# A change to a kernel

A Trainium2 kernel in raw Bass. Each change is traced through the code before it is run; then its result is given, and at the end why.

## The inputs

From the reference program:

~~~python
kernel_name = 'mk_flamingo_gated_d1_seqx_r4_3d1105'
~~~

The reference program's inputs, by name, type and shape:

~~~text
x: float32 [2, 512, 1024]
ctx_4096: float32 [2, 1024, 1024]
g_xattn: float32 [1]
g_ffn: float32 [1]
L0_xattn_x1_scale: float32 [1]
L0_xattn_x1_zp: float32 [1]
L0_xattn_x2_scale: float32 [1]
L0_xattn_x2_zp: float32 [1]
L0_ffn_W_gate: float32 [1024, 8]
L0_ffn_b_gate: float32 [8]
L0_ffn_W_e: float32 [8, 1024, 1024]
L0_ffn_b_e: float32 [8, 1024]
~~~

## The kernel

This version passes the check below. Parts that the changes do not touch are left out, as marked.

~~~python
import concourse.bass as bass
from concourse import mybir
from contextlib import ExitStack
def flamingo_gated_moe(nc, x, ctx_kv, small, W_gate, W_e, b_e, out):
    f32, f32r, bf16, f16 = mybir.dt.float32, mybir.dt.float32r, mybir.dt.bfloat16, mybir.dt.float16
    i32, u32, u8 = mybir.dt.int32, mybir.dt.uint32, mybir.dt.uint8
    ALU, ACT = mybir.AluOpType, mybir.ActivationFunctionType
    AX = mybir.AxisListType
    P = 128
    B, S, D = x.shape
    E = W_e.shape[0]
    KT = D // P
    NT = B * S // P
# ... lines 14 to 20 stand in the diff
    EPS = 1e-5
    WSZ = KT * D
    NCH = 4
    CK = KT // NCH
    CW = WSZ // NCH
    x_t = x.rearrange("b (n p) d -> (b n) p d", p=P)
    out_rows = out.rearrange("b s d -> (b s) d")
    out_t = out.rearrange("b (n p) d -> (b n) p d", p=P)
    ctx_t = ctx_kv.rearrange("b (k p) d -> (b k) p d", p=P)
    w_t = W_e.rearrange("e p k h -> p e k h")
    y_dram = nc.dram_tensor("y_scratch", (NT * P, D), f32, kind="Internal").ap()
    y_t = y_dram.rearrange("(n p) d -> n p d", p=P)
    NQ = 4
    QD = D // NQ
    QP = P // NQ
    y_quarters = y_dram.rearrange("t (q d) -> (t q) d", q=NQ)
    ctx = ExitStack()
    with ctx:
        def sb(name, shape, dt):
            return ctx.enter_context(nc.sbuf_tensor(name, shape, dt))
        def sem(name):
            return ctx.enter_context(nc.semaphore(name))
        KB = 1024
        arena = sb("arena", [P, 200 * KB], u8)
        base = nc.sbuf_base - 200 * KB
        def at(name, shape, dt, off):
            return nc.alloc_sbuf_tensor_at(name, shape, dt, offset=base + off)
        WHI, WLO, STG, YT, GB, RES, BIA = 0, 64 * KB, 128 * KB, 160 * KB, 176 * KB, 184 * KB, 192 * KB
        w_hi = at("w_hi", [P, 2 * WSZ], f32r, WHI)
        w_lo = at("w_lo", [P, 2 * WSZ], f32r, WLO)
        stage = at("stage", [P, KT, D], f32, STG)
        yT_hi = [at(f"yT_hi{q}", [P, KT, P], f32r, YT + 4 * KB * q) for q in range(2)]
        yT_lo = [at(f"yT_lo{q}", [P, KT, P], f32r, YT + 8 * KB + 4 * KB * q) for q in range(2)]
        y_rows = [at(f"y_rows{q}", [P, D], f32, GB + 4 * KB * q) for q in range(2)]
        res = [at(f"res{q}", [P, D], f32, RES + 4 * KB * q) for q in range(2)]
        bias = at("bias", [P, 2 * D], f32, BIA)
        xt = at("xt", [P, NT, D], f32, WHI + 32 * KB)
        q1T = at("q1T", [P, NT, KT, P], bf16, WLO + 16 * KB)
# ... lines 59 to 65 stand in the diff
        u8c = at("u8c", [P, 4, D], u8, RES)
        ident_b = sb("ident_b", [P, P], bf16)
        ident_f = sb("ident_f", [P, P], f32)
        ones_b = at("ones_b", [P, P], bf16, YT + 8 * KB)
        before = at("before", [P, P], bf16, YT + 8 * KB + 256)
        iota_f = at("iota_f", [P, 32], f32, YT + 8 * KB + 512)
        wg = at("wg", [P, KT, E], f32, YT + 10 * KB)
        tri = at("tri", [P, E + 1, E], f32, YT + 10 * KB + 256)
        iota_pe = at("iota_pe", [P, P, E], bf16, WLO + 32 * KB)
# ... lines 75 to 80 stand in the diff
        par = sb("par", [P, 6 + E], f32)
        bg = par[:, 6:6 + E]
        drv = sb("drv", [P, 16], f32)
        INV1, INV2, D1, D2, C1, C1D1, C1D2, C1KDD, C2, TX, TF, R1, R2, V1, V2, V3 = range(16)
# ... lines 85 to 87 left out
        def dv(c):
            return drv[:, c:c + 1]
# ... lines 90 to 93 left out
        lnv = sb("lnv", [P, 2, 6, NT], f32)
        STD, RST, T1, T2, AA, BB = range(6)
        rsum = sb("rsum", [P, NT], f32)
        lg = sb("lg", [P, TPB, E], f32)
        rank = sb("rank", [P, TPB, E], f32)
        sel = sb("sel", [P, NT + 1, E], bf16)
# ... lines 100 to 104 left out
        pL = sb("pL", [P, NT, E], bf16)
# ... lines 106 to 109 left out
        sv = at("sv", [P, 6, NS], f32, RES + 5 * KB)
        tokens = sb("tokens", [P, E * SPE], f32)
        tok_abs = sb("tok_abs", [P, E * SPE], f16)
# ... lines 113 to 122 stand in the diff
        ps = [ctx.enter_context(nc.psum_tensor(f"ps{i}", [P, HB * 512], f32)) for i in range(2)]
        ps_q = ctx.enter_context(nc.psum_tensor("ps_q", [P, KT, P], bf16))
        ps_y = ctx.enter_context(nc.psum_tensor("ps_y", [P, KT, P], f32))
        ps_s = ctx.enter_context(nc.psum_tensor("ps_s", [P, 512], f32))
        ps_c = ps_s[:, NT + NT * E:]
        ps_g = ps_q[:, :, :].rearrange("p k c -> p (k c)").bitcast(f32)
        ps_o = ps_s[:, :].bitcast(bf16).rearrange("p (k c) -> p k c", c=P)
# ... lines 130 to 138 stand in the diff
        s_ctx = [sem(f"ctx_landed{i}") for i in range(CB)]
        s_w = [sem(f"w_landed{c}") for c in range(NCH)]
        s_bias = [sem(f"bias_landed{q}") for q in range(2)]
# ... lines 142 to 164 left out
        s_att = sem("attn_in_psum")
        s_xn = sem("x_new_ready")
        s_rp = sem("rowsums_in_psum")
# ... lines 168 to 175 stand in the diff
        s_lg = sem("logits_read")
        s_sel = sem("selection_ready")
        s_cnt = sem("counts_in_psum")
        s_pos = sem("positions_read")
# ... lines 180 to 185 stand in the diff
        s_idx = sem("indices_ready")
        s_qidx = sem("quarter_indices_ready")
        s_col = sem("columns_ready")
        s_tab = sem("schedule_ready")
        s_hi = sem("w_hi_done")
# ... lines 191 to 197 stand in the diff
        s_el = sem("slot_yT_lo_ready")
        s_mm = sem("slot_matmuls_done")
        s_free = sem("slot_psum_free")
        s_post = sem("slot_result_ready")
        s_sc = sem("slot_scattered")
# ... lines 203 to 228 left out
        def wait_q1(eng, i):
            if i in POOL_Q1:
                eng.wait_ge(s_q1p, POOL_Q1.index(i) + 1)
            else:
                eng.wait_ge(s_q1, DVE_Q1.index(i) + 1)
        def wait_y(eng, i):
            eng.wait_ge(s_y, i + 1)
# ... lines 236 to 243 stand in the diff
            return n_used
        def entry(eng, field, slot, hi, lo=0):
            return eng.value_load(tab[0:1, bass.ds(slot + field, 1)], min_val=lo, max_val=hi)
        def settle(eng):
            eng.sem_inc(s_settled, 1)
        @block.sync
        def _(sp):
# ... lines 251 to 256 left out
            def load_w0(c):
                wait_quantised_ctx(sp, KT + 2 * c + 1)
                sp.dma_start(stage[:, CK * c:CK * (c + 1), :], w_t[:, 0, CK * c:CK * (c + 1), :]).then_inc(s_w[c], 16)
            def load_w1(c):
                sp.wait_ge(s_lo, c + 1)
                sp.dma_start(stage[:, CK * c:CK * (c + 1), :], w_t[:, 1, CK * c:CK * (c + 1), :]).then_inc(s_w[c], 16)
            def load_bias(e):
# ... lines 264 to 272 stand in the diff
            for k in (0, 1):
                load_ctx(k)
# ... lines 275 to 287 left out
            for i in range(2):
                store_y(i)
                load_w1(i)
            for i in range(2, TPB):
# ... lines 292 to 306 stand in the diff
                    settle(sp)
                    sp.wait_ge(s_lo, n * NCH - NCH + c + 1)
                    sp.dma_start(stage[:, CK * c:CK * (c + 1), :],
                                 w_t[:, bass.ds(n, 1), CK * c:CK * (c + 1), :].rearrange("p e k h -> p (e k) h")
                                 ).then_inc(s_w[c], 16)
                sp.wait_ge(s_post, entry(sp, BAS - 1, n, MAX_SLOTS, lo=1))
                settle(sp)
                for q in range(2):
                    with sp.If((n & 1) == q):
                        sp.dma_start(bias[:, q * D:(q + 1) * D],
# ... lines 317 to 322 stand in the diff
            pool.memset(ident_f[:, :], 0.0)
            pool.memset(ones_b[:, :], 1.0)
# ... lines 325 to 355 left out
            def link(ins):
                n_steps[0] += 1
                ins.then_inc(s_pp, 1)
                pool.wait_ge(s_pp, n_steps[0])
# ... lines 360 to 398 left out
            pool.wait_ge(s_att, TPB)
            pool.iota(iota_pe[:, :, :], [[1, P], [0, E]], base=0, channel_multiplier=0,
# ... lines 401 to 448 stand in the diff
            def quantise_ctx(k):
                act.wait_ge(s_ctx[k % CB], 16 * (k // CB + 1))
                if k >= 4:
                    wait_centred_ctx(act, k - 4)
                act.activation(u8c[:, k % 4, :], stage[:, k % CB, :], ACT.Identity, scale=dv(INV2),
                               bias=par[:, 3:4]).then_inc(s_uc, 1)
            def std(which, i, n, count):
                act.wait_ge(s_var[which], count)
                act.activation(lnv[:, which, STD, i:i + n], mv[:, which, i:i + n, 1], ACT.Sqrt,
                               bias=eps[:, :]).then_inc(s_std[which], 1)
            def keep_q1T(i):
                act.wait_ge(s_qt, i + 1)
                act.activation(q1T[:, i, :, :], (ps_o if i in (1, 3, 5) else ps_q)[:, :, :], ACT.Copy).then_inc(s_qe, 1)
            def keep_colsum_hi(b):
                act.wait_ge(s_cp, b + 1)
# ... lines 464 to 473 stand in the diff
                if i in YT_AFTER_GATE:
                    act.wait_ge(s_gate, YT_AFTER_GATE[i] + 1)
                act.activation(yT[YT_HOME[i]][:, :, :], ps_y[:, :, :], ACT.Copy).then_inc(s_ye, 1)
            def split_hi0(c):
# ... lines 478 to 483 stand in the diff
                    wait_q1(act, i - 2)
                act.activation(u8x[:, i % 2, :], xt[:, i, :], ACT.Identity, scale=lnv[:, 0, AA, i:i + 1],
                               bias=lnv[:, 0, BB, i:i + 1]).then_inc(s_xq, 1)
# ... lines 487 to 547 left out
            keep_yT(5)
            std(1, 7, 1, 6)
# ... lines 550 to 593 stand in the diff
        def _(dve):
            n_steps = [0]
            def link(ins):
                n_steps[0] += 1
                ins.then_inc(s_v, 1)
                dve.wait_ge(s_v, n_steps[0])
# ... lines 600 to 660 left out
            def read_rowsums(b):
                dve.wait_ge(s_rp, b + 1)
                dve.tensor_scalar(rsum[:, b * TPB:(b + 1) * TPB], rows_in[b],
                                  dv(C1D2), dv(C1KDD), ALU.mult, ALU.add).then_inc(s_rs, 1)
# ... lines 665 to 683 left out
            def sign(g):
                a, e = GROUPS[g]
                n = e - a
                r = slice(a, e)
                u = lambda t: t[:, 0:n, :]
                link(dve.tensor_scalar(u(flip), sel[:, r, :], -2.0, 1.0, ALU.mult, ALU.add))
                dve.tensor_tensor(sgn[:, r, :], u(flip), tok1[:, r].unsqueeze(2).to_broadcast([P, n, E]), ALU.mult)
                link(dve.scalar_tensor_tensor(u(nback), u(rank), float(TOPK),
                                              back[:, r].unsqueeze(2).to_broadcast([P, n, E]), ALU.is_ge, ALU.mult))
            def positions(g):
                a, e = GROUPS[g]
                r = slice(a, e)
                u = lambda t: t[:, 0:e - a, :]
                dve.wait_ge(s_cnt, g + 1)
                dve.tensor_tensor(u(pos), u(nback), ps_c[:, a * E:e * E].rearrange("p (i e) -> p i e", e=E),
                                  ALU.add).then_inc(s_pos, 1)
                dve.wait_ge(s_pos, g + 1)
                link(dve.tensor_scalar(pH[:, r, :], u(pos), 1.0 / P, -0.498, ALU.mult, ALU.add))
                link(dve.scalar_tensor_tensor(pL[:, r, :], pH[:, r, :], -float(P), u(pos), ALU.mult, ALU.add))
            def slot_matrix(g):
                a, e = GROUPS[g]
                r = slice(a * E, e * E)
                per_slot = lambda t: t[:, a:e, :].rearrange("p i e -> p (i e)").unsqueeze(2).to_broadcast([P, (e - a) * E, SPE])
                link(dve.tensor_tensor(cmp[:, r, :], per_slot(pH),
                                       iota_f[:, 0:SPE].unsqueeze(1).to_broadcast([P, (e - a) * E, SPE]), ALU.is_equal))
                dve.tensor_tensor(R[:, r, :], cmp[:, r, :], per_slot(sgn), ALU.mult).then_inc(s_R, 1)
            def make_onehot(i):
                dve.tensor_tensor(onehot[i][:, :, :], pL[:, i, :].unsqueeze(1).to_broadcast([P, P, E]),
                                  iota_pe[:, :, :], ALU.is_equal).then_inc(s_oh, 1)
# ... lines 713 to 720 stand in the diff
                dve.tensor_tensor(w_lo[:, dst], stage[:, CK * c:CK * (c + 1), :].rearrange("p k h -> p (k h)"),
                                  w_hi[:, dst].bitcast(f32), ALU.subtract).then_inc(s_lo, 1)
# ... lines 723 to 768 left out
            select(0)
            scales(1, 6, 1, 5)
# ... lines 771 to 809 stand in the diff
            ends = base_[:, 1:E].unsqueeze(1).to_broadcast([P, NS, E - 1])
            starts = base_[:, 0:E - 1].unsqueeze(1).to_broadcast([P, NS, E - 1])
            per_expert = lambda a: a.unsqueeze(1).to_broadcast([P, NS, E - 1])
            link(dve.tensor_tensor(sc[:, 0], slot_no, ends, ALU.is_ge))
# ... lines 814 to 868 stand in the diff
            pe.wait_ge(s_const, 1)
            def keep_clock(n, into):
                for _ in range(n):
                    pe.matmul(into, ident_b[:, :], fill[:, :], start=True, stop=True)
# ... lines 873 to 906 left out
            def transpose_y(i):
                wait_y(pe, i)
                if i == 0:
                    pe.wait_ge(s_rs, 1)
# ... lines 911 to 917 stand in the diff
                    pe.wait_ge(s_qe, i + 1)
                    for k in range(KT):
                        last = pe.matmul(rows_in[b][:, i % TPB:i % TPB + 1], q1T[:, i, k, :], ones_b[:, 0:1],
                                         start=(k == 0), stop=(k == KT - 1))
                last.then_inc(s_rp, 1)
            def gate(i):
                if i == 0:
                    pe.wait_ge(s_wg, 16)
# ... lines 926 to 935 stand in the diff
                                     start=(k == 0), stop=(k == KT - 1))
                last.then_inc(s_gate, 1)
            def counts(g):
                first, end = GROUPS[g]
                if end == NT:
                    end = NT + 1
                pe.wait_ge(s_sel, g + 1)
                if g:
                    pe.wait_ge(s_pos, g)
                cols = lambda a: ps_c[:, a * E:end * E].rearrange("p (i e) -> p i e", e=E)
                pe.matmul(cols(first), before[:, :], sel[:, first:end, :], start=True, stop=False)
                for j in range(min(end - 1, NT)):
                    a = max(first, j + 1)
# ... lines 949 to 954 stand in the diff
                    pe.wait_ge(s_oh, i + 1)
                    for e in range(E):
                        last = pe.matmul(ps_i[:, e * SPE:(e + 1) * SPE], onehot[i][:, :, e], R[:, i * E + e, :],
                                         start=False, stop=(i == NT - 1 and e == E - 1))
                if end == NT:
                    last.then_inc(s_idx_ps, 1)
# ... lines 961 to 1029 left out
            attend_quarters(7, 0, 2)
            transpose_y(4)
# ... lines 1032 to 1072 stand in the diff
                    if k % CK == 0:
                        pe.wait_ge(s_lo, expert * NCH + (k // CK + 1))
# ... lines 1075 to 1107 left out
    got = tuple(r.results[0][f"out_{i}_dram"] for i in range(len(_OUTS)))
    return got[0]
~~~

## The check

Each version is built for the chip and then run in the instruction-level simulator with its race detector on. The run must end, and the outputs must be finite and agree with the reference within bounds. A version can fail by a data race, a semaphore race, a deadlock, NaN or inf, wrong values, a read of memory that it has not written, or a refusal by the build. The simulator fills memory that was never written with NaN and refuses most reads of bytes that still belong to an earlier tile. The race detector takes semaphore waits and drains, with what follows from them, as order. Queue order serves between TensorE's matmuls and transposes, except in the row-tile case below; on another engine it does not order a compute instruction's write after an earlier compute instruction's read, whatever the distance. It also counts as data races, when nothing orders them, two engines on one PSUM bank and 32-partition quadrant, reads included; two matmuls from different row tiles of one tiling mode into one bank and quadrant; and two Pool instructions in which different Q7 cores both read or both write the same 16 partitions, the cores being counted from each operand's start partition. A wait on an engine's compute instruction covers its earlier compute instructions. Most reads of SBUF or PSUM bytes last written under another tensor's name are refused, padding included.

## Change 1, to the kernel above

~~~diff
--- before.py
+++ after.py
@@ -14,7 +14,7 @@
     TPB = S // P
     HB = D // 512
     TOPK = 2
-    MAX_SLOTS = (TOPK * NT * P - E) // P + E
+    MAX_SLOTS = (TOPK * NT * P - E) // P + E + 1
     SPE = B * S // P
     NS = MAX_SLOTS + 4
     QMID = 128.0
@@ -59,7 +59,10 @@
         q2 = at("q2", [P, B * KT, D], bf16, WLO + 32 * KB)
         q1 = at("q1", [P, 4, D], bf16, BIA)
         yT = [at(f"yT{q}", [P, KT, P], f32, (YT, YT + 4 * KB, WLO + 40 * KB, WLO + 44 * KB)[q]) for q in range(4)]
-        y = [at(f"y{q}", [P, D], f32, GB + 4 * KB * q) for q in range(2)]
+        NY = 3
+        y = [at(f"y{q}", [P, D], f32, (GB, GB + 4 * KB, RES + 4 * KB)[q]) for q in range(NY)]
+        yE_hi = at("yE_hi", [P, KT, P], f32r, WLO + 56 * KB)
+        yE_lo = at("yE_lo", [P, KT, P], f32r, WLO + 60 * KB)
         CB = KT
         cs = at("cs", [P, B, D], bf16, YT + 12 * KB)
         u8x = at("u8x", [P, 2, D], u8, WLO + 14 * KB)
@@ -75,6 +78,7 @@
         pw = at("pw", [P, 4, TPB, E, E], bf16, WLO + 34 * KB)
         cmp = at("cmp", [P, NT * E, SPE], f16, WLO + 36 * KB)
         R = at("R", [P, NT * E, SPE], f16, WLO + 37 * KB)
+        oh_first = [at(f"oh_first{b}", [P, TPB, P], bf16, WLO + 38 * KB + KB * b) for b in range(B)]
         onehot = [at(f"onehot{i}", [P, P, E], bf16, WLO + 40 * KB + 2 * KB * i) for i in range(NT)]
         tok1 = sb("tok1", [P, NT], f32)
         back = sb("back", [P, NT], f32)
@@ -113,10 +117,13 @@
         spread = at("spread", [P, NQ, P], f16, YT + 8 * KB + 768)
         quarter = sb("quarter", [P, 1], f32)
         svi = sb("svi", [P, NS], u8)
-        tab = sb("tab", [P, 4 * NS + E + 1], i32)
-        EXPERT, WOFF, NXT, COL, BAS = 0, NS, 2 * NS, 3 * NS, 4 * NS
-        idx = sb("idx", [P, E * SPE], u32)
-        weight = sb("weight", [P, E * SPE], f32)
+        tab = sb("tab", [P, 2 * NS + E + 1], i32)
+        PACK, COL, BAS = 0, NS, 2 * NS
+        PACK_MAX = E * SPE * E * E - 1
+        idx = sb("idx", [P, (E + 1) * SPE], u32)
+        weight = sb("weight", [P, (E + 1) * SPE], f32)
+        early = sb("early", [P, 12], f32)
+        FULL, NFULL, THR, A0, W0, A1, V1F, W1, N1 = range(9)
         qidx = sb("qidx", [P, (E + 1) * SPE, NQ], u32)
         gidx = sb("gidx", [P, 2, NQ], u32)
         sidx = sb("sidx", [P, 2], u32)
@@ -130,9 +137,12 @@
         ps_k = ps_y[:, :, :].rearrange("p k c -> p (k c)")
         ps_i = ps[1][:, 0:E * SPE]
         ps_r = ps[1][:, 512:512 + NQ * E * SPE]
+        first_in = ps_s[:, 48:49]
+        full_in = ps_s[:, 49:50]
+        second_in = ps_s[:, 50:52]
         rows_in = (ps_k[:, 0:TPB], ps_s[:, 0:TPB])
-        gates_in = (ps_s[:, NT:NT + TPB * E], ps_g[:, 0:TPB * E], ps[0][:, 0:E])
-        GROUPS = ((0, TPB), (TPB, NT - 1), (NT - 1, NT))
+        gates_in = (ps_s[:, NT:NT + TPB * E], ps_g[:, 0:TPB * E])
+        GROUPS = ((0, TPB), (TPB, NT))
         s_par = sem("small_inputs_landed")
         s_wg = sem("gate_landed")
         s_x = [sem(f"x_landed{i}") for i in range(NT)]
@@ -168,8 +178,9 @@
         s_rs = sem("rowsums_ready")
         s_y = sem("y_ready")
         s_oa = sem("x_new_with_rowsum")
+        s_oap = sem("x_new_with_rowsum_by_pool")
         s_oi = sem("x_new_stored")
-        s_ys = [sem(f"y_stored{q}") for q in range(2)]
+        s_ys = [sem(f"y_stored{q}") for q in range(NY)]
         s_yt = sem("yT_in_psum")
         s_ye = sem("yT_ready")
         s_gate = sem("gating_in_psum")
@@ -180,6 +191,10 @@
         s_iota = sem("positions_pattern_ready")
         s_oh = sem("onehots_ready")
         s_R = sem("slot_matrix_ready")
+        s_ohf = sem("first_onehots_ready")
+        s_fp = sem("first_rows_placed")
+        s_fx = sem("first_row_numbers_ready")
+        s_first = sem("first_rows_gathered")
         s_idx_ps = sem("indices_in_psum")
         s_abs = sem("token_numbers_ready")
         s_spread = sem("token_numbers_spread")
@@ -191,7 +206,6 @@
         s_lo = sem("w_lo_done")
         s_gi = sem("slot_indices_ready")
         s_pp = sem("params_step")
-        s_perm = sem("first_rows_in_order")
         s_g = [sem(f"gathered{q}") for q in range(2)]
         s_tp = sem("slot_yT_in_psum")
         s_eh = sem("slot_yT_hi_ready")
@@ -236,8 +250,8 @@
         def slab(i):
             return i % 2 if i < TPB else (i + 1) % 2
         def slots(eng, body):
-            n_used = eng.value_load(tab[0:1, BAS + E:BAS + E + 1], min_val=E, max_val=MAX_SLOTS)
-            with eng.Fori(0, (MAX_SLOTS + 1) // 2) as turn:
+            n_used = eng.value_load(tab[0:1, BAS + E:BAS + E + 1], min_val=E + 1, max_val=MAX_SLOTS)
+            with eng.Fori(1, (MAX_SLOTS + 1) // 2) as turn:
                 for q in range(2):
                     with eng.If(turn * 2 + q < n_used):
                         body(turn * 2 + q, q, turn)
@@ -264,9 +278,12 @@
                 sp.dma_start(bias[:, e * D:(e + 1) * D], b_e[e].partition_broadcast(P)).then_inc(s_bias[e], 16)
             def store_y(i):
                 wait_y(sp, i)
-                sp.dma_start(y_t[i], y[i % 2][:, :]).then_inc(s_ys[i % 2], 16)
+                sp.dma_start(y_t[i], y[i % NY][:, :]).then_inc(s_ys[i % NY], 16)
             def store_x_new(i):
-                sp.wait_ge(s_oa, i + 1)
+                if i < TPB:
+                    sp.wait_ge(s_oap, i + 1)
+                else:
+                    sp.wait_ge(s_oa, i - TPB + 1)
                 sp.dma_start(out_t[i], xt[:, i, :]).then_inc(s_oi, 16)
             for i in (0, 1):
                 load_x(i)
@@ -292,15 +309,18 @@
                 store_y(i)
             for i in range(TPB):
                 store_x_new(i)
+            store_y(4)
             sp.wait_ge(s_qt, NT)
             for e in range(2):
                 load_bias(e)
+            store_y(5)
+            load_w1(2)
+            store_y(6)
+            store_y(7)
+            load_w1(3)
             for i in range(TPB, NT):
-                store_y(i)
-            for i in range(TPB, NT - 2):
                 store_x_new(i)
-            load_w1(2)
-            load_w1(3)
+            sp.wait_ge(s_tab, 1)
             with sp.Fori(2, E) as n:
                 for c in range(NCH):
                     sp.wait_ge(s_hi, n * NCH - NCH + c + 1)
@@ -317,6 +337,12 @@
                                      b_e[bass.ds(n, 1), :].rearrange("a d -> (a d)").partition_broadcast(P)
                                      ).then_inc(s_bias[q], 16)
                 sp.nop()
+            n_used = sp.value_load(tab[0:1, BAS + E:BAS + E + 1], min_val=E + 1, max_val=MAX_SLOTS)
+            sp.wait_ge(s_sc, n_used * 16)
+            settle(sp)
+            sp.wait_ge(s_g[0], ((n_used + 2) >> 1) * (16 * NQ))
+            sp.wait_ge(s_g[1], ((n_used + 1) >> 1) * (16 * NQ) + 16)
+            settle(sp)
         @block.gpsimd
         def _(pool):
             pool.memset(ident_b[:, :], 0.0)
@@ -401,48 +427,63 @@
                       allow_small_or_imprecise_dtypes=True).then_inc(s_iota, 1)
             centre_q1(6)
             def add_rowsum(i):
-                pool.wait_ge(s_rs, i // TPB + 1)
+                pool.wait_ge(s_rs, 1)
                 wait_y(pool, i)
-                pool.tensor_scalar(xt[:, i, :], xt[:, i, :], rsum[:, i:i + 1], 1.0, ALU.add, ALU.mult).then_inc(s_oa, 1)
-            for i in range(NT):
-                add_rowsum(i)
-            for i in (NT - 2, NT - 1):
-                pool.wait_ge(s_oa, i + 1)
-                pool.dma_start(out_t[i], xt[:, i, :]).then_inc(s_sc, 16)
+                pool.tensor_scalar(xt[:, i, :], xt[:, i, :], rsum[:, i:i + 1], 1.0, ALU.add, ALU.mult).then_inc(s_oap, 1)
+            def split_lo0(c):
+                pool.wait_ge(s_hi, c + 1)
+                pool.wait_ge(s_rs, c - 1)
+                pool.wait_ge(s_att, TPB * (c - 1))
+                pool.wait_ge(s_lo, c)
+                dst = slice(c * CW, (c + 1) * CW)
+                pool.tensor_tensor(w_lo[:, dst], stage[:, CK * c:CK * (c + 1), :].rearrange("p k h -> p (k h)"),
+                                   w_hi[:, dst].bitcast(f32), ALU.subtract).then_inc(s_lo, 1)
             def gather(q):
                 for b in range(NQ):
                     pool.indirect_dma_start(out=y_rows[q][:, b * QD:(b + 1) * QD], out_offset=None, in_=y_quarters[:, :],
                                             in_offset=bass.IndirectOffsetOnAxis(ap=gidx[:, q, b:b + 1], axis=0)
                                             ).then_inc(s_g[q], 16)
-            for q in range(2):
-                pool.wait_ge(s_ys[q], 16 * NT // 2)
-            pool.wait_ge(s_idx, 1)
-            pool.indirect_dma_start(out=y_rows[0][:, :], out_offset=None, in_=y_dram[:, :],
-                                    in_offset=bass.IndirectOffsetOnAxis(ap=idx[:, 0:1], axis=0)).then_inc(s_g[0], 16)
+            for i in range(TPB):
+                add_rowsum(i)
+            split_lo0(2)
+            for i in range(TPB - 1, TPB - 1 - NY, -1):
+                pool.wait_ge(s_ys[i % NY], 16 * (i // NY + 1))
+            pool.wait_ge(s_fx, 1)
+            pool.indirect_dma_start(out=res[0][:, :], out_offset=None, in_=y_dram[:, :],
+                                    in_offset=bass.IndirectOffsetOnAxis(ap=sidx[:, 0:1], axis=0)).then_inc(s_first, 16)
+            split_lo0(3)
+            for i in range(NT - 1, NT - 1 - NY, -1):
+                pool.wait_ge(s_ys[i % NY], 16 * (i // NY + 1))
+            pool.wait_ge(s_fx, 2)
+            pool.indirect_dma_start(out=y_rows[1][:, :], out_offset=None, in_=y_dram[:, :],
+                                    in_offset=bass.IndirectOffsetOnAxis(ap=sidx[:, 1:2], axis=0)).then_inc(s_g[1], 16)
             pool.wait_ge(s_gi, 1)
+            gather(0)
+            pool.wait_ge(s_oi, 16 * NT)
+            def scatter(q):
+                pool.indirect_dma_start(out=out_rows[:, :],
+                                        out_offset=bass.IndirectOffsetOnAxis(ap=sidx[:, q:q + 1], axis=0),
+                                        in_=res[q][:, :], in_offset=None, compute_op=ALU.add).then_inc(s_sc, 16)
+            pool.wait_ge(s_gi, 2)
             gather(1)
-            pool.wait_ge(s_gi, 2)
-            pool.wait_ge(s_perm, 2)
+            pool.wait_ge(s_post, 1)
+            scatter(0)
+            pool.wait_ge(s_gi, 3)
             gather(0)
-            pool.wait_ge(s_oi, 16 * (NT - 2))
-            pool.wait_ge(s_sc, 32)
+            pool.wait_ge(s_sc, 16)
+            pool.wait_ge(s_post, 2)
+            scatter(1)
             def step(slot, q, turn):
-                pool.wait_ge(s_gi, slot * 2 + 3)
+                pool.wait_ge(s_gi, slot + 2)
                 settle(pool)
                 gather(1 - q)
-                pool.wait_ge(s_gi, slot * 2 + 4)
-                pool.wait_ge(s_sc, slot * 16 + 32)
+                pool.wait_ge(s_sc, slot * 16)
                 settle(pool)
                 pool.wait_ge(s_post, slot + 1)
                 settle(pool)
-                pool.indirect_dma_start(out=out_rows[:, :],
-                                        out_offset=bass.IndirectOffsetOnAxis(ap=sidx[:, q:q + 1], axis=0),
-                                        in_=res[q][:, :], in_offset=None, compute_op=ALU.add).then_inc(s_sc, 16)
+                scatter(q)
             pool.wait_ge(s_tab, 1)
-            n = slots(pool, step)
-            pool.wait_ge(s_sc, n * 16 + 32)
-            pool.wait_ge(s_g[0], ((n + 2) >> 1) * (16 * NQ) + 16)
-            pool.wait_ge(s_g[1], ((n + 3) >> 1) * (16 * NQ))
+            slots(pool, step)
         @block.scalar
         def _(act):
             act.dma_start(par[:, :], small.partition_broadcast(P)).then_inc(s_par, 16)
@@ -464,10 +505,10 @@
                 act.activation(cs[:, b, :], (ps_k if b == 0 else ps[0])[:, :], ACT.Copy).then_inc(s_csh, 1)
             def normalise(i):
                 act.wait_ge(s_ab[1], SCALE2[i])
-                if i >= 2:
-                    act.wait_ge(s_ys[i % 2], 16 * (i // 2))
-                    act.wait_ge(s_yt, i - 1)
-                act.activation(y[i % 2][:, :], xt[:, i, :], ACT.Identity, scale=lnv[:, 1, AA, i:i + 1],
+                if i >= NY:
+                    act.wait_ge(s_ys[i % NY], 16 * (i // NY))
+                    act.wait_ge(s_yt, i - NY + 1)
+                act.activation(y[i % NY][:, :], xt[:, i, :], ACT.Identity, scale=lnv[:, 1, AA, i:i + 1],
                                bias=lnv[:, 1, BB, i:i + 1]).then_inc(s_y, 1)
             def keep_yT(i):
                 act.wait_ge(s_yt, i + 1)
@@ -478,6 +519,9 @@
                 act.wait_ge(s_w[c], 16)
                 act.activation(w_hi[:, c * CW:(c + 1) * CW], stage[:, CK * c:CK * (c + 1), :].rearrange("p k h -> p (k h)"),
                                ACT.Copy).then_inc(s_hi, 1)
+            def add_rowsum(i):
+                act.wait_ge(s_rs, 2)
+                act.activation(xt[:, i, :], xt[:, i, :], ACT.Identity, bias=rsum[:, i:i + 1]).then_inc(s_oa, 1)
             def quantise_x(i):
                 act.wait_ge(s_ab[0], i // 2 + 1)
                 if i >= 2:
@@ -550,44 +594,42 @@
             keep_yT(6)
             normalise(7)
             keep_yT(7)
-            def evacuate_hi(slot, q):
-                act.activation(yT_hi[q][:, :, :], ps_y[:, :, :], ACT.Copy).then_inc(s_eh, 1)
-            def pick_rows(slot, q):
-                col = entry(act, COL, slot, (E + 1) * SPE - 1)
+            def evacuate_hi(slot, into):
+                act.wait_ge(s_tp, slot + 1)
+                act.activation(into[:, :, :], ps_y[:, :, :], ACT.Copy).then_inc(s_eh, 1)
+            def pick_rows(q, col):
                 act.activation(gidx[:, q, :], qidx[:, bass.ds(col, 1), :].rearrange("p c b -> p (c b)"),
                                ACT.Copy).then_inc(s_gi, 1)
+            def split_hi(c, half, chunk):
+                act.wait_ge(s_w[c], chunk)
+                act.activation(w_hi[:, bass.ds(half * WSZ + c * CW, CW)],
+                               stage[:, CK * c:CK * (c + 1), :].rearrange("p k h -> p (k h)"),
+                               ACT.Copy).then_inc(s_hi, 1)
+            for i in range(TPB, NT - 1):
+                add_rowsum(i)
+            evacuate_hi(0, yE_hi)
+            add_rowsum(NT - 1)
+            evacuate_hi(1, yT_hi[1])
+            act.wait_ge(s_col, 1)
+            cols = [act.value_load(tab[0:1, COL + i:COL + i + 1], min_val=0, max_val=(E + 1) * SPE - 1) for i in (2, 3)]
             act.wait_ge(s_qidx, 1)
-            act.wait_ge(s_col, 1)
-            pick_rows(1, 1)
-            pick_rows(2, 0)
-            act.wait_ge(s_g[0], 16)
-            for h in range(HB):
-                act.activation(res[0][:, h * 512:(h + 1) * 512].rearrange("p (k q c) -> p k q c", q=NQ, c=QP),
-                               y_rows[0][:, :].rearrange("p (q k c) -> p k q c", q=NQ, c=QP)[:, h * KT // 2:(h + 1) * KT // 2],
-                               ACT.Copy).then_inc(s_perm, 1)
-            act.wait_ge(s_tp, 1)
-            evacuate_hi(0, 0)
+            pick_rows(0, cols[0])
+            pick_rows(1, cols[1])
+            act.wait_ge(s_oi, 16 * NT)
+            for c in range(NCH):
+                split_hi(c, 1, 32)
+            evacuate_hi(2, yT_hi[0])
             act.wait_ge(s_tab, 1)
-            act.wait_ge(s_oi, 16 * (NT - 2))
-            act.wait_ge(s_sc, 32)
+            pick_rows(0, act.value_load(tab[0:1, COL + 4:COL + 5], min_val=0, max_val=(E + 1) * SPE - 1))
             def step(slot, q, turn):
-                act.wait_ge(s_mm, slot + 1)
-                nxt = entry(act, NXT, slot, E - 1)
-                def split_hi(c):
-                    act.wait_ge(s_w[c], nxt * 16 + 16)
-                    act.activation(w_hi[:, bass.ds((nxt & 1) * WSZ + c * CW, CW)],
-                                   stage[:, CK * c:CK * (c + 1), :].rearrange("p k h -> p (k h)"),
-                                   ACT.Copy).then_inc(s_hi, 1)
-                act.wait_ge(s_tp, slot + 2)
-                evacuate_hi(slot + 1, 1 - q)
-                pick_rows(slot + 3, 1 - q)
-                act.wait_ge(s_sc, slot * 16 + 16)
+                act.wait_ge(s_mm, slot)
                 settle(act)
-                col = entry(act, COL, slot, E * SPE - 1)
-                act.activation(sidx[:, q:q + 1], idx[:, bass.ds(col, 1)], ACT.Copy).then_inc(s_gi, 1)
+                nxt = (entry(act, PACK, slot, PACK_MAX) >> 3) & (E - 1)
+                evacuate_hi(slot + 1, yT_hi[1 - q])
+                pick_rows(1 - q, entry(act, COL, slot + 3, (E + 1) * SPE - 1))
                 with act.If(nxt > 0):
                     for c in range(NCH):
-                        split_hi(c)
+                        split_hi(c, nxt & 1, nxt * 16 + 16)
                 act.nop()
             slots(act, step)
         @block.vector
@@ -713,8 +755,33 @@
             def x_stats(i):
                 dve.wait_ge(s_x[i], 16)
                 stats(0, i, i // 2 + 1 if i % 2 else 0)
-            def evacuate_lo(q):
-                dve.tensor_tensor(yT_lo[q][:, :, :], ps_y[:, :, :], yT_hi[q][:, :, :].bitcast(f32),
+            def first_onehot(b):
+                r = slice(b * TPB, (b + 1) * TPB)
+                dve.tensor_tensor(oh_first[b][:, :, :], pL[:, r, 0:1].to_broadcast([P, TPB, P]),
+                                  iota_pe[:, :, 0].unsqueeze(1).to_broadcast([P, TPB, P]), ALU.is_equal).then_inc(s_ohf, 1)
+            def fl(c):
+                return early[:, c:c + 1]
+            def rows_of(q, tokens_in, magnitude):
+                link(dve.scalar_tensor_tensor(fl(magnitude), tokens_in, -1.0, tokens_in, ALU.mult, ALU.max))
+                dve.tensor_scalar(sidx[:, q:q + 1], fl(magnitude), 1.0, -1.0, ALU.max, ALU.add).then_inc(s_fx, 1)
+            def first_rows():
+                dve.wait_ge(s_fp, 1)
+                link(dve.tensor_copy(fl(V1F), first_in))
+                rows_of(0, fl(V1F), A0)
+                link(dve.tensor_scalar(fl(FULL), full_in, float(P), None, ALU.is_ge))
+                dve.tensor_scalar(fl(W0), fl(V1F), 0.0, dv(C2), ALU.is_lt, ALU.mult)
+                dve.tensor_scalar(fl(NFULL), fl(FULL), -1.0, 1.0, ALU.mult, ALU.add)
+                link(dve.tensor_scalar(fl(THR), fl(FULL), float(S), -float(S), ALU.mult, ALU.add))
+            def second_rows():
+                dve.wait_ge(s_fp, 2)
+                link(dve.tensor_scalar(fl(N1), second_in[:, 1:2], fl(FULL), None, ALU.mult))
+                link(dve.scalar_tensor_tensor(fl(V1F), second_in[:, 0:1], fl(NFULL), fl(N1), ALU.mult, ALU.add))
+                rows_of(1, fl(V1F), A1)
+                dve.tensor_scalar(fl(W1), fl(V1F), fl(THR), dv(C2), ALU.is_lt, ALU.mult)
+            def evacuate_lo(slot, into):
+                dve.wait_ge(s_eh, slot + 1)
+                hi = yE_hi if into is yE_lo else yT_hi[yT_lo.index(into)]
+                dve.tensor_tensor(into[:, :, :], ps_y[:, :, :], hi[:, :, :].bitcast(f32),
                                   ALU.subtract).then_inc(s_el, 1)
             def split_lo(c, chunk_no, dst):
                 dve.wait_ge(s_hi, chunk_no)
@@ -771,39 +838,32 @@
             sign(0)
             positions(0)
             dve.wait_ge(s_iota, 1)
-            make_onehot(0)
             x_new(7)
             stats(1, 7, 6)
-            make_onehot(1)
+            first_onehot(0)
             slot_matrix(0)
             scales(1, 7, 1, 6)
-            make_onehot(2)
-            make_onehot(3)
+            first_rows()
+            for i in range(TPB):
+                make_onehot(i)
+            read_rowsums(1)
             select(1)
             sign(1)
             positions(1)
+            first_onehot(1)
+            slot_matrix(1)
             make_onehot(4)
-            read_rowsums(1)
+            second_rows()
             make_onehot(5)
-            slot_matrix(1)
-            select(2)
             make_onehot(6)
-            sign(2)
-            positions(2)
-            slot_matrix(2)
             make_onehot(7)
-            dve.wait_ge(s_idx_ps, 1)
-            link(dve.tensor_copy(tokens[:, :], ps_i))
-            dve.scalar_tensor_tensor(tok_abs[:, :], tokens[:, :], -1.0, tokens[:, :], ALU.mult, ALU.max).then_inc(s_abs, 1)
+            evacuate_lo(0, yE_lo)
             count, base_, rest = cnt[:, 0, :], cnt[:, 1, :], cnt[:, 2, :]
-            dve.wait_ge(s_abs, 1)
-            dve.tensor_scalar(idx[:, :], tok_abs[:, :], 1.0, -1.0, ALU.max, ALU.add).then_inc(s_idx, 1)
             link(dve.tensor_scalar(cnt8[:, :], ps_c[:, NT * E:(NT + 1) * E], 1.0 / P, 0.494, ALU.mult, ALU.add))
             link(dve.tensor_scalar(count[:, 0:E], cnt8[:, :], 1.0, None, ALU.max))
-            dve.wait_ge(s_spread, 1)
-            dve.tensor_scalar(qidx[:, 0:E * SPE, :].rearrange("p c b -> p b c"), ps_r.rearrange("p (b c) -> p b c", b=NQ),
-                              float(NQ), quarter[:, :], ALU.mult, ALU.add).then_inc(s_qidx, 1)
-            dve.tensor_scalar(rest[:, 0:E], count[:, 0:E], -1.0, float(SPE), ALU.mult, ALU.add)
+            link(dve.tensor_scalar(count[:, 0:1], count[:, 0:1], fl(NFULL), 2.0, ALU.add, ALU.max))
+            link(dve.tensor_scalar(rest[:, 0:E], count[:, 0:E], -1.0, float(SPE), ALU.mult, ALU.add))
+            dve.tensor_tensor(rest[:, 0:1], rest[:, 0:1], fl(NFULL), ALU.add)
             link(dve.tensor_tensor(tri9[:, :, :], tri[:, :, :], count[:, 0:E].unsqueeze(1).to_broadcast([P, E + 1, E]), ALU.mult))
             link(dve.tensor_reduce(base_[:, 0:E + 1], tri9[:, :, :], axis=AX.X, op=ALU.add))
             slot_no = iota_f[:, 0:NS].unsqueeze(2).to_broadcast([P, NS, E - 1])
@@ -814,55 +874,74 @@
             dve.tensor_reduce(sv[:, 0, :], sc[:, 0], axis=AX.X, op=ALU.add)
             link(dve.tensor_tensor(sc[:, 1], sc[:, 0], per_expert(rest[:, 0:E - 1]), ALU.mult))
             link(dve.tensor_reduce(sv[:, 1, :], sc[:, 1], axis=AX.X, op=ALU.add))
-            dve.tensor_tensor(tab[:, COL:COL + NS], sv[:, 1, :], iota_f[:, 0:NS], ALU.add).then_inc(s_col, 1)
+            link(dve.scalar_tensor_tensor(sv[:, 2, :], sv[:, 1, :], fl(NFULL), iota_f[:, 0:NS], ALU.subtract, ALU.add))
+            dve.tensor_copy(tab[:, COL:COL + NS], sv[:, 2, :]).then_inc(s_col, 1)
+            dve.wait_ge(s_idx_ps, 1)
+            link(dve.tensor_copy(tokens[:, :], ps_i))
+            dve.scalar_tensor_tensor(tok_abs[:, :], tokens[:, :], -1.0, tokens[:, :], ALU.mult, ALU.max).then_inc(s_abs, 1)
             link(dve.tensor_tensor(sc[:, 0], slot_no, starts, ALU.is_equal))
             link(dve.tensor_tensor(sc[:, 1], sc[:, 0], per_expert(iota_f[:, 1:E]), ALU.mult))
             link(dve.tensor_reduce(sv[:, 4, :], sc[:, 1], axis=AX.X, op=ALU.add))
-            dve.tensor_copy(tab[:, NXT:NXT + NS], sv[:, 4, :])
-            dve.tensor_scalar(weight[:, :], tokens[:, :], 0.0, dv(C2), ALU.is_lt, ALU.mult)
-            link(dve.tensor_scalar(svi[:, :], sv[:, 0, :], 0.5, -0.25, ALU.mult, ALU.add))
-            link(dve.tensor_copy(sv[:, 2, :], svi[:, :]))
-            link(dve.scalar_tensor_tensor(sv[:, 3, :], sv[:, 2, :], -2.0, sv[:, 0, :], ALU.mult, ALU.add))
-            dve.tensor_copy(tab[:, EXPERT:EXPERT + NS], sv[:, 0, :])
-            dve.tensor_scalar(tab[:, WOFF:WOFF + NS], sv[:, 3, :], float(WSZ), None, ALU.mult)
+            dve.wait_ge(s_spread, 1)
+            dve.tensor_scalar(qidx[:, 0:E * SPE, :].rearrange("p c b -> p b c"), ps_r.rearrange("p (b c) -> p b c", b=NQ),
+                              float(NQ), quarter[:, :], ALU.mult, ALU.add).then_inc(s_qidx, 1)
+            link(dve.scalar_tensor_tensor(sv[:, 3, :], sv[:, 4, :], float(E), sv[:, 0, :], ALU.mult, ALU.add))
+            dve.scalar_tensor_tensor(tab[:, PACK:PACK + NS], sv[:, 2, :], float(E * E), sv[:, 3, :], ALU.mult, ALU.add)
             dve.tensor_copy(tab[:, BAS:BAS + E + 1], base_[:, 0:E + 1]).then_inc(s_tab, 1)
+            dve.wait_ge(s_abs, 1)
+            dve.tensor_scalar(idx[:, 0:E * SPE], tok_abs[:, :], 1.0, -1.0, ALU.max, ALU.add).then_inc(s_idx, 1)
+            dve.tensor_scalar(weight[:, 0:E * SPE], tokens[:, :], 0.0, dv(C2), ALU.is_lt, ALU.mult)
             dve.wait_ge(s_idx, 1)
             dve.wait_ge(s_tab, 1)
             def turn_rows(q, quartered):
-                dve.wait_ge(s_g[q], quartered * (16 * NQ) + (16 if q == 0 else 0))
+                dve.wait_ge(s_g[q], quartered * (16 * NQ) + 16 * q)
                 settle(dve)
                 dve.transpose(ps_y[:, :, :].rearrange("p k (b r) -> p k b r", b=NQ),
                               y_rows[q][:, :].rearrange("p (b k r) -> p k b r", b=NQ, k=KT)).then_inc(s_tp, 1)
-            dve.wait_ge(s_eh, 1)
-            evacuate_lo(0)
-            for c in range(NCH // 2, NCH):
-                split_lo(c, c + 1, slice(c * CW, (c + 1) * CW))
-            dve.wait_ge(s_el, 1)
+            def add_bias(q, half):
+                dve.tensor_tensor(res[q][:, :], ps[q][:, :], bias[:, bass.ds(half * D, D)], ALU.add).then_inc(s_free, 1)
+            def weigh(q, by):
+                dve.tensor_scalar(res[q][:, :], res[q][:, :], 0.0, by, ALU.max, ALU.mult).then_inc(s_post, 1)
+            def split_lo1(c):
+                split_lo(c, NCH + c + 1, slice(WSZ + c * CW, WSZ + (c + 1) * CW))
+            evacuate_lo(1, yT_lo[1])
+            split_lo1(0)
+            dve.wait_ge(s_bias[0], 16)
+            dve.wait_ge(s_mm, 1)
+            add_bias(0, 0)
+            dve.wait_ge(s_free, 3)
+            weigh(0, fl(W0))
+            split_lo1(1)
+            turn_rows(0, 1)
+            evacuate_lo(2, yT_lo[0])
+            split_lo1(2)
+            dve.wait_ge(s_el, 3)
             turn_rows(1, 1)
-            dve.wait_ge(s_oi, 16 * (NT - 2))
-            dve.wait_ge(s_sc, 32)
+            split_lo1(3)
+            dve.wait_ge(s_mm, 2)
+            add_bias(1, 0)
+            dve.wait_ge(s_free, 4)
+            weigh(1, fl(W1))
             def step(slot, q, turn):
-                nxt = entry(dve, NXT, slot, E - 1)
-                dve.wait_ge(s_eh, slot + 2)
-                evacuate_lo(1 - q)
+                pack = entry(dve, PACK, slot, PACK_MAX)
+                expert, nxt, col = pack & (E - 1), (pack >> 3) & (E - 1), pack >> 6
+                evacuate_lo(slot + 1, yT_lo[1 - q])
                 dve.wait_ge(s_el, slot + 2)
-                turn_rows(q, turn + 1 + q)
+                turn_rows(q, turn + 1)
                 with dve.If(nxt > 0):
                     for c in range(NCH):
                         split_lo(c, nxt * NCH + c + 1, bass.ds((nxt & 1) * WSZ + c * CW, CW))
-                woff = entry(dve, WOFF, slot, WSZ)
-                expert = entry(dve, EXPERT, slot, E - 1)
                 for b in range(2):
-                    with dve.If(woff == b * WSZ):
+                    with dve.If((expert & 1) == b):
                         dve.wait_ge(s_bias[b], ((expert + 2) >> 1) * 16)
                         settle(dve)
-                col = entry(dve, COL, slot, E * SPE - 1)
-                dve.wait_ge(s_mm, slot + 2)
-                dve.wait_ge(s_sc, slot * 16 + 16)
-                dve.tensor_tensor(res[q][:, :], ps[q][:, :], bias[:, bass.ds(woff >> 3, D)], ALU.add).then_inc(s_free, 1)
+                dve.wait_ge(s_sc, slot * 16 - 16)
+                settle(dve)
+                dve.tensor_copy(sidx[:, q:q + 1], idx[:, bass.ds(col, 1)])
+                dve.wait_ge(s_mm, slot + 1)
+                add_bias(q, expert & 1)
                 dve.wait_ge(s_free, slot + 3)
-                dve.tensor_scalar(res[q][:, :], res[q][:, :], 0.0, weight[:, bass.ds(col, 1)],
-                                  ALU.max, ALU.mult).then_inc(s_post, 1)
+                weigh(q, weight[:, bass.ds(col, 1)])
             slots(dve, step)
         @block.tensor
         def _(pe):
@@ -911,7 +990,7 @@
                 if i >= 1:
                     pe.wait_ge(s_ye, i)
                 for k in range(KT):
-                    last = pe.transpose(ps_y[:, k, :], y[i % 2][:, k * P:(k + 1) * P], ident_f[:, :])
+                    last = pe.transpose(ps_y[:, k, :], y[i % NY][:, k * P:(k + 1) * P], ident_f[:, :])
                 last.then_inc(s_yt, 1)
             def rowsums(b):
                 for i in range(b * TPB, (b + 1) * TPB):
@@ -926,10 +1005,8 @@
                     pe.wait_ge(s_qe, 6)
                 if i == TPB:
                     pe.wait_ge(s_qe, NT)
-                if i == NT - 1:
-                    pe.wait_ge(s_xn, NT)
                 pe.wait_ge(s_ye, i + 1)
-                g = i // TPB + i // (NT - 1)
+                g = i // TPB
                 into = gates_in[g][:, (i - GROUPS[g][0]) * E:(i - GROUPS[g][0] + 1) * E]
                 for k in range(KT):
                     last = pe.matmul(into, yT[YT_HOME[i]][:, k, :], wg[:, k, :],
@@ -949,6 +1026,37 @@
                     last = pe.matmul(cols(a), ones_b[:, :], sel[:, j:j + 1, :].to_broadcast([P, end - a, E]),
                                      start=False, stop=(j == min(end - 1, NT) - 1))
                 last.then_inc(s_cnt, 1)
+            def full_count():
+                for j in range(TPB):
+                    pe.matmul(full_in, ones_b[:, :], sel[:, j, 0:1], start=(j == 0), stop=(j == TPB - 1))
+            def place_first():
+                pe.wait_ge(s_ohf, 1)
+                pe.wait_ge(s_R, 1)
+                for i in range(TPB):
+                    for c in (0, TPB):
+                        last = pe.matmul(first_in, oh_first[0][:, i, :], R[:, i * E, c:c + 1],
+                                         start=(i == 0 and c == 0), stop=(i == TPB - 1 and c == TPB))
+                last.then_inc(s_fp, 1)
+            def place_second():
+                pe.wait_ge(s_ohf, 2)
+                pe.wait_ge(s_R, 2)
+                for i in range(NT):
+                    last = pe.matmul(second_in, oh_first[i // TPB][:, i % TPB, :], R[:, i * E, 0:2],
+                                     start=(i == 0), stop=(i == NT - 1))
+                last.then_inc(s_fp, 1)
+            def turn_first(rows):
+                in_order = rows[:, :].rearrange("p (q k c) -> p k q c", q=NQ, c=QP)
+                for k in range(KT):
+                    last = pe.transpose(ps_y[:, k, :], in_order[:, k], ident_f[:, :])
+                last.then_inc(s_tp, 1)
+            def products(q, lhs, w, first, end):
+                for k in range(first, end):
+                    for h in range(HB):
+                        last = pe.matmul(ps[q][:, h * 512:(h + 1) * 512], lhs[:, k, :],
+                                         w[:, k * D + h * 512:k * D + (h + 1) * 512],
+                                         start=(k == 0 and w is w_hi and lhs in (yE_hi, yT_hi[1])),
+                                         stop=(k == KT - 1 and lhs in (yE_lo, yT_lo[1])))
+                return last
             def place_rows(g, first, end):
                 pe.wait_ge(s_R, g + 1)
                 for i in range(first, end):
@@ -1032,41 +1140,63 @@
             attend_quarters(7, 2, 4)
             counts(0)
             fold(7)
+            full_count()
             transpose_y(5)
             gate(4)
             transpose_y(6)
             gate(5)
+            place_first()
             gate(6)
             pe.wait_ge(s_xn, NT - 1)
             pe.matmul(ps_i.rearrange("p (a b) -> p a b", b=E), ones_b[:, :],
                       sel[:, NT:NT + 1, :].to_broadcast([P, SPE, E]), start=True, stop=False)
-            place_rows(0, 0, 2)
             transpose_y(7)
             rowsums(1)
+            place_rows(0, 0, 1)
+            gate(7)
+            place_rows(0, 1, 3)
+            pe.wait_ge(s_ye, NT)
+            pe.wait_ge(s_first, 16)
+            turn_first(res[0])
             counts(1)
-            gate(7)
-            place_rows(0, 2, TPB)
-            counts(2)
-            place_rows(1, TPB, NT - 1)
-            place_rows(2, NT - 1, NT)
-            keep_clock(2, ps[0][:, 512:1024])
+            place_rows(0, 3, TPB)
+            pe.wait_ge(s_xn, NT)
+            pe.wait_ge(s_hi, NCH)
+            pe.wait_ge(s_eh, 1)
+            products(0, yE_hi, w_hi, 0, 3)
+            place_second()
+            products(0, yE_hi, w_hi, 3, KT)
+            pe.wait_ge(s_lo, 2)
+            products(0, yE_hi, w_lo, 0, 2)
+            place_rows(1, 4, 5)
+            products(0, yE_hi, w_lo, 2, 4)
+            place_rows(1, 5, 6)
+            pe.wait_ge(s_lo, 3)
+            products(0, yE_hi, w_lo, 4, 6)
+            place_rows(1, 6, 7)
+            pe.wait_ge(s_lo, 4)
+            products(0, yE_hi, w_lo, 6, KT)
+            place_rows(1, 7, NT)
+            pe.wait_ge(s_el, 1)
+            products(0, yE_lo, w_hi, 0, 3)
             pe.wait_ge(s_abs, 1)
             for b in range(NQ):
                 last = pe.matmul(ps_r[:, b * E * SPE:(b + 1) * E * SPE], spread[:, b, :], tok_abs[:, :], start=True, stop=True)
             last.then_inc(s_spread, 1)
-            keep_clock(14, ps[0][:, 512:1024])
-            for k in range(KT):
-                if k % (KT // 2) == 0:
-                    pe.wait_ge(s_perm, 1 + k // (KT // 2))
-                last = pe.transpose(ps_y[:, k, :], res[0][:, k * P:(k + 1) * P], ident_f[:, :])
-            last.then_inc(s_tp, 1)
-            keep_clock(6, ps[0][:, 512:1024])
+            products(0, yE_lo, w_hi, 3, 5)
+            pe.wait_ge(s_g[1], 16)
+            turn_first(y_rows[1])
+            products(0, yE_lo, w_hi, 5, KT).then_inc(s_mm, 1)
+            pe.wait_ge(s_qidx, 1)
+            pe.wait_ge(s_eh, 2)
+            products(1, yT_hi[1], w_hi, 0, KT)
+            products(1, yT_hi[1], w_lo, 0, KT)
+            pe.wait_ge(s_el, 2)
+            products(1, yT_lo[1], w_hi, 0, KT).then_inc(s_mm, 1)
             pe.wait_ge(s_tab, 1)
-            pe.wait_ge(s_idx_ps, 1)
-            pe.sem_inc(s_mm, 1)
             def step(slot, q, turn):
-                expert = entry(pe, EXPERT, slot, E - 1)
-                woff = entry(pe, WOFF, slot, WSZ)
+                expert = entry(pe, PACK, slot, PACK_MAX) & (E - 1)
+                woff = (expert & 1) * WSZ
                 pe.wait_ge(s_free, slot + 1)
                 pe.wait_ge(s_el, slot + 1)
                 for k in range(KT):
~~~

### Trace

1. Hunks in order:
- `MAX_SLOTS` +1, so `NS` grows.
- `y` gains a third tile at `RES + 4 * KB`; `yE_hi`/`yE_lo` at WLO+56/60 KB.
- `oh_first` at WLO+38 KB.
- `tab` is packed; `idx`/`weight` widen; `early` is new.
- `first_in`, `full_in`, `second_in` are columns 48..51 of `ps_s`; `GROUPS` becomes two.
- New semaphores `s_oap`, `s_ohf`, `s_fp`, `s_fx`, `s_first`; `s_ys` has three; `s_perm` is removed.
- `slots` starts at turn 1.
- SP reorders stores and takes the tail waits.
- Pool adds rowsums 0..3, `split_lo0`, early gathers, scatters.
- ACT cycles `y` by `NY`, adds rowsums 4..7, peels slots.
- DVE adds `first_rows`, `second_rows`, and table building after `evacuate_lo(0, yE_lo)`.
- PE adds `full_count`, `place_first`, `place_second`, peeled products.

2. Sizes. `stage` at 32 KiB is KT*D*4, so KT=8 and D=1024. `pack >> 3` with `& (E - 1)` gives E=8. The shape of `x`, [2, 512, 1024], gives S=512, TPB=4, NT=8. `MAX_SLOTS` = 2040//128 + 8 + 1 = 24 and NS = 28.

3. Do the WLO overlays collide? `R` takes 37..38 KB, `oh_first` 38..40, `onehot` 40..56, `yE_hi` 56..60, `yE_lo` 60..64. They are disjoint. `split_lo1(0)` writes 32..40 KB after DVE's `dve.wait_ge(s_idx_ps, 1)`, so PE has read `R` and `oh_first`. `split_lo1(3)` overwrites `yE_*` after `dve.wait_ge(s_mm, 1)`, so slot 0's products are finished. These close.

4. Pool `split_lo0(2)` writes WLO+16..24 KB, which holds `q1T` tiles 0..3. It waits `s_rs >= 1` and `s_att >= 4`; `s_rs` follows `rowsums(0)`, the reader of those tiles. For c=3 the waits are 2 and 8, covering tiles 4..7. That closes on the row-sum side; other readers of `q1T` are in lines left out.

5. Does Pool's order deadlock? The first gather needs `s_fx` 1, from DVE `first_rows`, which needs `s_fp` 1 from `place_first` after `gate(5)`. `place_first` needs `s_ohf` 1 and `s_R` 1, both incremented by DVE before `first_rows`. `split_lo0(3)` needs `s_rs` 2 from `read_rowsums(1)`, which needs `rowsums(1)`, placed on PE before `turn_first(res[0])`. No cycle appears.

6. The new `y[2]` covers RES+4096..8191 for D=1024 fp32. `sv = at("sv", [P, 6, NS], f32, RES + 5 * KB)` is untouched: 6*28*4 = 672 bytes, RES+5120..5791, inside `y[2]`. Tiles 2 and 5 use `y[2]`. `store_y(5)` is a DMA that reads it and increments `s_ys[2]` to 32.
Is that read ordered before DVE's first `sv` write, `dve.tensor_reduce(sv[:, 0, :], ...)`? `s_ys[2]` did not exist before the change, so unchanged hidden lines cannot wait on it. The printed waits are `normalise(5)` at 16, Pool's first loop (i=2) at 16, and Pool's second loop (i=5) at 32.

7. Does DVE inherit the third wait? Before `sv`, DVE waits `s_fp` 2, `s_cnt` 2, `s_rp` 2 and `s_eh` 1. `s_eh` 1 follows `s_tp` 1, then `s_first` 16, and that gather is issued before the i=5 wait. `s_fp` 2 comes from `place_second`, before PE waits on `s_g[1]`. The i=5 wait reaches others through `s_g[1]` and later Pool work, all after the `sv` writes. SP issuing later DMAs gives no completion order: the Trainium skill's DMA page says two DMAs through one queue are not ordered and that the order an author has is the completion semaphore. The DMA read of `y[2]` and the DVE write of `sv` are therefore unordered. Simulated time may separate them widely, but nothing fixes the order.

8. Now the `ps_s` bank, [P, 512] fp32, exactly one 2 KiB bank. `ps_c`, `rows_in[1]`, `gates_in[0]` and the three new column groups all lie in it. The PSUM page of the Trainium skill makes any two engines on one bank and quadrant collide whatever the columns, so each DVE read must be ordered against each PE write.

9. `first_rows` reads `first_in` and then `full_in`. After `place_first`, PE runs `gate(6)` into `ps_g`, waits `s_xn` 7, writes `ps_i`, then `transpose_y(7)` and `rowsums(1)`. The last writes `rows_in[1]` = `ps_s[:, 0:TPB]`. What would hold it behind DVE's reads? `transpose_y(7)` waits `s_y` 8, which needs `scales(1, 7, 1, 6)`, and DVE issues that before `first_rows`. It also waits `s_ye` 7. `rowsums(1)` waits `s_qe` up to 8 only. No PE wait there depends on `s_fx` or a later DVE increment. So `rowsums(1)` may write the bank while `dve.tensor_scalar(fl(FULL), full_in, ...)` reads it.

10. Likewise `positions(0)` reads `ps_c` after `s_cnt` 1. PE follows `counts(0)` with `fold(7)` and `full_count()`, which writes column 49 of the same bank without waiting `s_pos`. `fold` is left out; `x_new(7)` follows `positions(0)` on DVE, but no printed line shows `fold(7)` waiting for that. This is a further suspect. Later, `place_first` waits `s_R` 1, issued after `positions(0)`, which is too late to guard `full_count`.

11. `second_rows` reads `second_in`. PE's later writes go to `ps[0]`, `ps[1]` and `ps_y`, so that pair closes. `positions(1)` against `place_second` is held by `pe.wait_ge(s_R, 2)`.

12. Do the accumulation bits suffer? `full_count` and `place_first` use `start=True` in `ps_s`, clearing bits and not data, and `counts(0)` has already finished. `counts(1)` starts its own group. No value is lost there.

13. Weighing: steps 7 and 9 each give an unordered pair in the printed code, and step 10 probably a third. The earliest is on `ps_s`, either `full_count` against `positions(0)` or `rowsums(1)` against `first_rows`; `sv` over `y[2]` follows. No refusal or deadlock was found ahead of them. The forecast is a data race, most likely a PSUM bank conflict on `ps_s`. What tempers it is the hidden waits in `fold`.

Verdict before the run: it fails with a data race (chance of passing: 10 in 100).

### Result

The version was refused by the build.

~~~text
AssertionError: matmul: the stationary operand (lhsT) lowers to [[1024, 128], [256, 4], [1, 32]], which must be a [K, M] pattern with exactly one free dimension (got 3 dims including the partition dim); slice or rearrange lhsT so its free dims merge (the compiler back end: "RHS AP can only have one free dimension")
  line 1236, in kernel: flamingo_gated_moe(nc, *args)
  line 946, in flamingo_gated_moe: @block.tensor
  line 1160, in _: turn_first(res[0])
  line 1050, in turn_first: last = pe.transpose(ps_y[:, k, :], in_order[:, k], ident_f[:, :])
~~~

## Trying a fix

The message refuses `turn_first(res[0])`: stationary `in_order[:, k]` spans 128 partitions of pitch 1024, then 4 quarters 256 apart of 32 elements. Those free dimensions cannot merge: 256 is not 32. The change deleted the ACT permutation and moved it into this operand; `turn_first(y_rows[1])` repeats the slip. A repair can supply contiguous 128-column blocks in the same (q c) order that the weights need. ACT can copy into `y_rows[0]`, free once the store of `y[0]`'s tile 6 has landed, and needing no space. `evacuate_hi` separates its two uses, and `s_gi` 1 the later gather. The unordered pairs of trace steps 7, 9 and 10 are mended too: ACT waits for store 5, `full_in` is read before `s_fx` 1, which `rowsums(1)` awaits, and `full_count` follows `s_R` 1.

~~~diff
--- before.py
+++ after.py
@@ -196,4 +196,5 @@
         s_fx = sem("first_row_numbers_ready")
         s_first = sem("first_rows_gathered")
+        s_perm = sem("first_rows_in_order")
         s_idx_ps = sem("indices_in_psum")
         s_abs = sem("token_numbers_ready")
@@ -608,6 +609,16 @@
             for i in range(TPB, NT - 1):
                 add_rowsum(i)
+            def order_rows(rows):
+                act.activation(y_rows[0][:, :].rearrange("p (k q c) -> p k q c", q=NQ, c=QP),
+                               rows[:, :].rearrange("p (q k c) -> p k q c", q=NQ, c=QP),
+                               ACT.Copy).then_inc(s_perm, 1)
+            for i in (NT - 2, NT - 3):
+                act.wait_ge(s_ys[i % NY], 16 * (i // NY + 1))
+            act.wait_ge(s_first, 16)
+            order_rows(res[0])
             evacuate_hi(0, yE_hi)
             add_rowsum(NT - 1)
+            act.wait_ge(s_g[1], 16)
+            order_rows(y_rows[1])
             evacuate_hi(1, yT_hi[1])
             act.wait_ge(s_col, 1)
@@ -768,6 +779,6 @@
                 dve.wait_ge(s_fp, 1)
                 link(dve.tensor_copy(fl(V1F), first_in))
+                link(dve.tensor_scalar(fl(FULL), full_in, float(P), None, ALU.is_ge))
                 rows_of(0, fl(V1F), A0)
-                link(dve.tensor_scalar(fl(FULL), full_in, float(P), None, ALU.is_ge))
                 dve.tensor_scalar(fl(W0), fl(V1F), 0.0, dv(C2), ALU.is_lt, ALU.mult)
                 dve.tensor_scalar(fl(NFULL), fl(FULL), -1.0, 1.0, ALU.mult, ALU.add)
@@ -1033,4 +1044,5 @@
                 pe.wait_ge(s_ohf, 1)
                 pe.wait_ge(s_R, 1)
+                full_count()
                 for i in range(TPB):
                     for c in (0, TPB):
@@ -1045,8 +1057,7 @@
                                      start=(i == 0), stop=(i == NT - 1))
                 last.then_inc(s_fp, 1)
-            def turn_first(rows):
-                in_order = rows[:, :].rearrange("p (q k c) -> p k q c", q=NQ, c=QP)
+            def turn_first():
                 for k in range(KT):
-                    last = pe.transpose(ps_y[:, k, :], in_order[:, k], ident_f[:, :])
+                    last = pe.transpose(ps_y[:, k, :], y_rows[0][:, k * P:(k + 1) * P], ident_f[:, :])
                 last.then_inc(s_tp, 1)
             def products(q, lhs, w, first, end):
@@ -1141,5 +1152,4 @@
             counts(0)
             fold(7)
-            full_count()
             transpose_y(5)
             gate(4)
@@ -1152,4 +1162,5 @@
                       sel[:, NT:NT + 1, :].to_broadcast([P, SPE, E]), start=True, stop=False)
             transpose_y(7)
+            pe.wait_ge(s_fx, 1)
             rowsums(1)
             place_rows(0, 0, 1)
@@ -1157,6 +1168,6 @@
             place_rows(0, 1, 3)
             pe.wait_ge(s_ye, NT)
-            pe.wait_ge(s_first, 16)
-            turn_first(res[0])
+            pe.wait_ge(s_perm, 1)
+            turn_first()
             counts(1)
             place_rows(0, 3, TPB)
@@ -1185,6 +1196,6 @@
             last.then_inc(s_spread, 1)
             products(0, yE_lo, w_hi, 3, 5)
-            pe.wait_ge(s_g[1], 16)
-            turn_first(y_rows[1])
+            pe.wait_ge(s_perm, 2)
+            turn_first()
             products(0, yE_lo, w_hi, 5, KT).then_inc(s_mm, 1)
             pe.wait_ge(s_qidx, 1)
~~~

Each stationary operand becomes 128 adjacent columns, so this refusal should go. The new waits look acyclic: the first gather needs only DVE `first_rows`, and the second needs `s_eh` 1, which ACT gives beforehand. The copies use the four-dimensional form that the kernel used before. The main risk is another refusal or race in the many other parts of the change, above all the register arithmetic on `pack` and overlays touched by left-out lines. Chance of passing: 42 in 100.

The patched version passed the check.

The pass confirms that the contiguous operands build and give right values; the patched version was not run on a chip. The patch cures the refusal, giving up direct transposes for two ACT copies that PE awaits. No run tested the extra ordering alone; step 10's pair rests on left-out lines of `fold`. "the first gather needs only DVE `first_rows`" is false: Pool also runs `split_lo0(2)` and waits on `s_ys` first.

## Why change 1 failed

The deciding rule is the build's own: a transpose passes its data as the stationary operand, which may have exactly one free dimension. Before change 1, ACT copied the rows into `res[0]` under `s_perm`, in two halves, and PE read `res[0][:, k * P:(k + 1) * P]`, 128 adjacent elements.

On a chip. The build refuses this version, so no program exists and nothing reaches a chip.

The trace in hindsight. No step visited `pe.transpose(ps_y[:, k, :], in_order[:, k], ident_f[:, :])`. Step 1 noted that `s_perm` is removed, but no step asked what its copies had done. Step 13's "No refusal or deadlock was found ahead of them" rests on operand patterns that were never expanded, and its forecast of a data race missed the refusal that came first.

The pairs of steps 7 and 9, and the suspected one of step 10, were never put to the detector, since the build stopped first. The patched version orders those pairs and passed with the race detector on, so no run shows whether the detector would have reported them.

To carry over. When a change gives a matmul or a TensorE transpose a new stationary operand, for example a rearranged view in place of a deleted reordering copy, expand the view to [step, count] pairs and check that its free dims merge into one.
